# A change to a kernel

A Trainium2 kernel in raw Bass. Each change is traced through the code before it is run; then its result is given, and at the end why.

## The inputs

The reference program's inputs, by name, type and shape:

~~~text
L0_attn_X: float32 [4, 1024, 256]
L0_attn_Wq: float32 [256, 256]
L0_attn_Wk: float32 [256, 256]
L0_attn_Wv: float32 [256, 256]
L0_attn_Wo: float32 [256, 256]
L0_ffn_SU_ug: float32 [256]
L0_ffn_SU_dp: float32 [1024]
L0_ffn_Wscale_ug: float32 [2048]
L0_ffn_Wscale_dp: float32 [256]
L0_ffn_W_up: float32 [1024, 256]
L0_ffn_W_gate: float32 [1024, 256]
L0_ffn_W_down: float32 [256, 1024]
~~~

## The kernel

This version passes the check below. Parts that the changes do not touch are left out, as marked.

~~~python
import concourse.bass as bass
from concourse import mybir
from contextlib import ExitStack
F32 = mybir.dt.float32
F32R = mybir.dt.float32r
BF16 = mybir.dt.bfloat16
ALU = mybir.AluOpType
ACT = mybir.ActivationFunctionType
AX = mybir.AxisListType
P = 128
B, T, D, H, DH = (4, 1024, 256, 16, 16)
INTER = 1024
SCALE = DH ** (-0.5)
EPS = 1e-05
CH = 512
NTOK = B * T
NCHUNK = NTOK // CH
QC = T // CH
TPC = CH // P
DC = D // P
IB = INTER // P
TB = T // P
HG = 4
NG = H // HG
NU = B * NG
NPAIR = HG // 2
SLOT = 64
ROWS = 3 * DH
IMAGES = 2 * DH
VW = 2 * DH
HALF = DH // 2
NEG = -1e+30
LOWEST = -3e+38
SUMS = CH * H // P
LAST = NCHUNK - 1
TILES = []
# ... lines 37 to 40 left out
NT = len(TILES)
LOW_TILES = sum(i < TPC for i, _, _, _ in TILES)
STEPS = [(0, (0,)), (0, (1,)), (0, (2, 3))] + [(1, (j,)) for j in range(6)] + [(1, (6, 7))]
NS = len(STEPS)
# ... lines 45 to 47 left out
NDIAG = sum(diagonal(s) for s in range(NS))
DIAG_TO = [sum(diagonal(x) for x in range(s + 1)) for s in range(NS)]
def key_blocks(s):
    c, js = STEPS[s]
    at = 0
    for j in js:
        yield j, at, first(c, j), CH - first(c, j)
        at += CH - first(c, j)
WIDTH = [sum(b[3] for b in key_blocks(s)) for s in range(NS)]
# ... lines 57 to 59 left out
QUARTERS = 4
# ... lines 61 to 65 left out
ORDER = (3, 4, 5, 0, 6, 1, 7, 2)
FFN_ORDER = (4, 0, 1, 2, 3, 5, 6, 7)
NTH_FFN = {ch: n for n, ch in enumerate(FFN_ORDER)}
NEARLY = 3
PLACES = 4
# ... lines 71 to 82 left out
NUG, NW = (4, 6)
PART = 2 * INTER // NUG
UG_PARTS = (2, 0, 3, 1)
FOLDS = {(-1, 0): (0, 1), (0, 0): (2,), (0, 2): (3,), (1, 1): (4,), (1, 2): (5,)}
# ... lines 87 to 108 left out
NR = NS // 2
NROUND = NR * (NU + 1)
ROUND_TILES = 4
# ... lines 112 to 114 left out
PV_BANK = 7
LATE_HALVES = ((PV_BANK, slice(0, CH // 2)), (5, slice(CH // 2, CH)))
END = round_of(NU - 1, 0)
FIN = ((LAST - 1, slice(0, CH)), (LAST, slice(0, CH // 2)), (LAST, slice(CH // 2, CH)))
CHAIN = [{'load': -3, 'recip': -2, 'keep': -1, 'spread': 0, 'scale': 1, 'high': 2, 'low': 2, 'more': 3, 'piece': 4,
# ... lines 120 to 127 left out
for what, later in (('load', -2), ('recip', -1), ('keep', -1), ('spread', 0), ('scale', 1), ('high', 2), ('low', 2)):
    chain_at[END + later, what] = LAST - 1
for what, later in (('load', 1), ('recip', 1), ('keep', 2), ('spread', 2), ('scale', 2), ('high', 3), ('low', 3)):
    chain_at[END + later, what] = LAST
groups_of = lambda ch: NG - 1 if ch >= LAST - 1 else NG
rows_of = lambda ch, o: HG * DH * min(NG // DC, groups_of(ch) - NG // DC * o)
at = lambda z, what: chain_at.get((z, what))
todo = []
for n in range(NEARLY, NCHUNK):
# ... lines 137 to 139 left out
COST = {'turn': 0.45, 'gate': 1.4, 'up': 1.4, 'down': 1.4, 'piece': 1.4, 'rows': 0.2, 'divide': 1.0}
EARLY_COST = 5.6
FFN_END = NROUND - 2
MOST = 3
# ... lines 144 to 147 left out
for (z, what), ch in chain_at.items():
# ... lines 149 to 156 left out
for z in range(NROUND):
# ... lines 158 to 161 left out
    while todo and done + COST[todo[0][0]] / 2 <= budget + 1e-9 and len(jobs_at[z]) < MOST + (z < NR) + 1:
# ... lines 163 to 167 left out
        jobs_at[z].append(todo.pop(0))
assert not todo
for z in range(NROUND - 1):
    kind, n, ib, *_ = jobs_at[z][-1] if jobs_at[z] else ('', 0, 0)
# ... lines 172 to 176 left out
LAST_FEATURES = max(z for j, z in job_round.items() if j[0] in ('gate', 'up'))
PAIR_A, PAIR_B, PAIR_C = ((0, 1), (2, 3), (4, 5))
KEPT = 6
pair_of, bank_of, before_of = ({}, {}, {})
holder = {bank: None for bank in range(7)}
def give(what, banks):
    before_of[what] = [x for m, x in enumerate(holder[b] for b in banks) if x and x not in [holder[b] for b in banks[:m]]]
    for bank in banks:
        holder[bank] = what
kept_open = False
for z in range(NROUND):
# ... lines 188 to 202 left out
    for m, j in enumerate(jobs):
        if m == early:
            for what in tiles[2:]:
                give(what, pair_of[what])
        if turn_of(j) not in bank_of:
            if j[0] == 'down' or (j[:2] != ('piece', LAST - 1) and (m == 0 or (not now and m == 3)) and not ends_kept):
                bank = KEPT
            else:
                bank = spare[0]
                spare.reverse()
            assert bank != KEPT or not kept_open
            bank_of[turn_of(j)] = bank
            give(turn_of(j), (bank,))
        if j[0] == 'down':
            kept_open = not ends_turn(j)
    if not jobs and not now:
        for what in tiles[2:]:
            give(what, pair_of[what])
# ... lines 221 to 230 left out
HID_AT = 16512
WUG_AT = 69248
NA, NUP = (3, 2)
QK_LOADS = 8
class Shared:
    def __init__(self, nc, ctx):
        sb = lambda name, shape, dt=F32: ctx.enter_context(nc.sbuf_tensor(name, shape, dt))
        sem = lambda name: ctx.enter_context(nc.semaphore(name))
# ... lines 239 to 270 left out
def load_qk(eng, scr, q, k, v, half, done):
    b, g = divmod(v, NG)
    for which, dst, lead, tail in ((0, q, DH, 0), (1, k, 0, IMAGES)):
        for e in range(2):
            for row, n in ((SLOT * e + lead, IMAGES), (SLOT * e + tail, DH)):
                src = scr['qk'][which, b, half, 0:n, g, e, :, :]
                eng.dma_start(dst[row:row + n, half, :, :].bitcast(F32), src).then_inc(done, 16)
def ffn_features(pe, ps, sh, bank, ib, first_col, done):
    cols = slice(first_col + ib * P, first_col + (ib + 1) * P)
    terms = [(w, a, d) for d in range(DC)
             for w, a in ((sh.wug_hi, sh.xh), (sh.wug_hi, sh.xl), (sh.wug_lo, sh.xh))]
    for m, (w, a, d) in enumerate(terms):
        last = pe.matmul(ps[:, bank, :], w[:, d, cols], a[:, d, :], start=m == 0, stop=m == len(terms) - 1)
    last.then_inc(done, 1)
def ffn_down(pe, ps, sh, bank, n, o, q):
    per = IB // QUARTERS
    pe.wait_ge(sh.hl_ok, nth_hid(n, per * (q + 1)))
    cols = slice(o * P, (o + 1) * P)
    for ib in range(per * q, per * (q + 1)):
        for k, (w, h) in enumerate(((sh.wd_hi, sh.hid_hi), (sh.wd_hi, sh.hid_lo), (sh.wd_lo, sh.hid_hi))):
            last = pe.matmul(ps[:, bank, :], w[:, ib, cols], h[:, ib, :], start=ib == 0 and k == 0,
                             stop=ib == IB - 1 and k == 2)
    last.then_inc(sh.down_ok, 1)
def gate_tanh(act, ps, sh, bank, n, ib):
    m = nth_hid(n, ib)
    act.wait_ge(sh.gate_ok, m + 1)
    if m >= NA:
        act.wait_ge(sh.hl_ok, m - NA + 1)
    act.activation(sh.a_sb[:, m % NA, :], ps[:, bank, :], ACT.Tanh, scale=sh.half_gate[:, ib:ib + 1]).then_inc(sh.t_ok, 1)
def take_up(act, ps, sh, bank, n, ib):
    m = nth_hid(n, ib)
    act.wait_ge(sh.up_ok, m + 1)
    if m >= NUP:
        act.wait_ge(sh.hid_ok, m - NUP + 1)
    act.mul(sh.u_sb[:, m % NUP, :], ps[:, bank, :], sh.half_both[:, ib:ib + 1]).then_inc(sh.u_ok, 1)
def outer_tanh(act, ps, sh, bank, n, o):
    act.wait_ge(sh.down_ok, nth_down(n, o, QUARTERS - 1) + 1)
    if n:
        act.wait_ge(sh.y_out[o], 16 * n)
    act.activation(sh.y_sb[:, o, :], ps[:, bank, :], ACT.Tanh, scale=sh.half_down[:, o:o + 1]).then_inc(sh.ty_ok, 1)
def gated_part(dve, ps, sh, bank, n, ib):
    m = nth_hid(n, ib)
    dve.wait_ge(sh.t_ok, m + 1)
    dve.scalar_tensor_tensor(sh.a_sb[:, m % NA, :], sh.a_sb[:, m % NA, :], 1.0, ps[:, bank, :],
                             ALU.add, ALU.mult).then_inc(sh.a_ok, 1)
def outer_gate(dve, ps, sh, bank, n, o):
    dve.wait_ge(sh.ty_ok, DC * n + o + 1)
    dve.scalar_tensor_tensor(sh.y_sb[:, o, :], sh.y_sb[:, o, :], 1.0, ps[:, bank, :],
                             ALU.add, ALU.mult).then_inc(sh.y_ok, 1)
def hidden(pool, sh, n, ib):
    m = nth_hid(n, ib)
    pool.wait_ge(sh.a_ok, m + 1)
    pool.wait_ge(sh.u_ok, m + 1)
    pool.tensor_tensor(sh.a_sb[:, m % NA, :], sh.a_sb[:, m % NA, :], sh.u_sb[:, m % NUP, :],
                       op=ALU.mult).then_inc(sh.hid_ok, 1)
def wait_hidden(eng, sh, n, ib):
    eng.wait_ge(sh.hid_ok, nth_hid(n, ib) + 1)
    if n:
        eng.wait_ge(sh.down_ok, nth_down(n - 1, DC - 1, ib // 2) + 1)
def hidden_low(pool, sh, n, ib):
    m = nth_hid(n, ib)
    pool.wait_ge(sh.hh_ok, m + 1)
    pool.tensor_tensor(sh.hid_lo[:, ib, :], sh.a_sb[:, m % NA, :], sh.hid_hi[:, ib, :].bitcast(F32),
                       op=ALU.subtract).then_inc(sh.hl_ok, 1)
def store_gate(eng, scr, sh, n, o):
    eng.wait_ge(sh.y_ok, DC * n + o + 1)
    eng.dma_start(scr['gate'][FFN_ORDER[n], o], sh.y_sb[:, o, :]).then_inc(sh.y_out[o], 16)
def first_block(nc, ps, io, scr, sh):
# ... lines 339 to 341 left out
    with ctx:
        sb = lambda name, shape, dt=F32: ctx.enter_context(nc.sbuf_tensor(name, shape, dt))
        sem = lambda name: ctx.enter_context(nc.semaphore(name))
# ... lines 345 to 389 left out
            def load_x(k):
                eng.dma_start(x_sb[:, k % 2], x_d[ORDER[k]]).then_inc(x_in[k % 2], 16)
            def load_ug(i):
                src = io['wug'].rearrange('(c p) n -> p c n', p=P)
                part = UG_PARTS[i]
                eng.dma_start(wug[:, i], src[:, :, part * PART:(part + 1) * PART]).then_inc(ug_in[i], 16)
            def load_table(half):
                cols = slice(half * CH, (half + 1) * CH)
                eng.dma_start(table[:, :, cols], io['table'][:, :, cols]).then_inc(table_in[half], 16)
            def store_kinds(k, which):
                b, half = divmod(ORDER[k], QC)
                for n in range(4):
                    if n == 0:
                        eng.wait_ge(kind_hi_ok[which], k + 1)
                    if n == 2:
                        eng.wait_ge(kind_lo_ok[which], k + 1)
                    dst = scr['qk'][which, b, half, n * HALF:(n + 1) * HALF, :, :, :, :]
                    eng.dma_start(dst.rearrange('r g e x t -> (r g e x) t'),
                                  kinds[which][:, n, :].bitcast(F32)).then_inc(sh.qk_out[which], 16)
            def store_v(k, n):
                eng.wait_ge(v_taken, 2 * k + n + 1)
                b, half = divmod(ORDER[k], QC)
                dst = scr['v'][b, :, :, TPC * half + 2 * n:TPC * half + 2 * n + 2, :]
                eng.dma_start(dst.rearrange('g p t n -> p g (t n)'),
                              v_st[:, n].rearrange('p g t n -> p g (t n)')).then_inc(sh.v_out[n], 16)
# ... lines 415 to 445 left out
        def _(pool):
            def rsqrt(c):
                pool.wait_ge(var_ok, c + 1)
                pool.tensor_tensor(sh.rstd[:, ORDER[c], :], var_eps[:, :], minus_half[:, :], op=ALU.pow).then_inc(rstd_ok, 1)
                pool.wait_ge(rstd_ok, c + 1)
                pool.tensor_tensor(sh.shift_x[:, ORDER[c], :], minus_mean[:, c % 2, :], sh.rstd[:, ORDER[c], :],
                                   op=ALU.mult).then_inc(centred, 1)
            def rotate(c, which):
                pool.wait_ge(turned, 2 * c + which + 1)
                r = rot[which]
                pool.tensor_tensor(r[:, 0, 0, :], r[:, 0, 0, :], r[:, 0, 1, :], op=ALU.subtract)
                pool.tensor_tensor(r[:, 1, 0, :], r[:, 1, 0, :], r[:, 1, 1, :], op=ALU.add).then_inc(rot_ok[which], 1)
            def queries_low(c):
                pool.wait_ge(kind_hi_ok[0], c + 1)
                pool.wait_ge(rot_ok[0], c + 1)
                pool.tensor_tensor(kinds[0][:, 2:4, :], rot[0][:, :, 0, :], kinds[0][:, 0:2, :].bitcast(F32),
                                   op=ALU.subtract).then_inc(kind_lo_ok[0], 1)
            def fold_down(stage):
                step = 1 << stage
                pool.wait_ge(d_in, 16)
                if stage:
                    pool.wait_ge(d_fold, stage)
                src, dst = (wd[:, i].rearrange('p (a two b) n -> p a two b n', two=2, b=step)
                            for i in (stage % 2, 1 - stage % 2))
                for o, op in ((0, ALU.add), (1, ALU.subtract)):
                    last = pool.tensor_tensor(dst[:, :, o], src[:, :, 0], src[:, :, 1], op=op)
                last.then_inc(d_fold, 1)
# ... lines 473 to 490 left out
            DOWN_FOLDS = {(0, 0): (1,)}
# ... lines 492 to 527 left out
            def transposes(c):
                bank = pair_at['X', c]
                pe.wait_ge(xn_ok, c + 1)
                wait_banks(('X', c))
                for d in range(DC):
                    for t in range(TPC):
                        last = pe.transpose(ps[:, bank + d, t * P:(t + 1) * P], x_sb[:, c % 2, t, d * P:(d + 1) * P],
                                            sh.ident[:, :])
                last.then_inc(xt_ok, 1)
# ... lines 537 to 592 left out
            def folds(k, place):
                for i in folds_at(k, place):
                    fold_weights(i)
# ... lines 596 to 621 left out
        def _(act):
            def normalise(c):
                act.wait_ge(x_in[c % 2], 16 * (c // 2 + 1))
                act.wait_ge(centred, c + 1)
                for t in range(TPC):
                    last = act.activation(x_sb[:, c % 2, t, :], x_sb[:, c % 2, t, :], ACT.Identity,
                                          bias=sh.shift_x[:, ORDER[c], t:t + 1],
                                          scale=sh.rstd[:, ORDER[c], t:t + 1])
                last.then_inc(xn_ok, 1)
            def take_xh(c):
                bank = pair_at['X', c]
                act.wait_ge(xt_ok, c + 1)
                if c >= 2:
                    act.wait_ge(v_ok, 2 * (c - 1))
                if c >= 3 and c % 2:
                    act.wait_ge(sh.gate_ok, IB * (c - 1) // 2)
                    act.wait_ge(sh.up_ok, IB * (c - 1) // 2)
                act.copy(xh[c % 2][:, :, :], ps[:, bank:bank + 2, :]).then_inc(xh_ok, 1)
            def kinds_high(c, which):
                act.wait_ge(rot_ok[which], c + 1)
                if c:
                    act.wait_ge(sh.qk_out[which], 16 * 4 * c)
                act.copy(kinds[which][:, 0:2, :], rot[which][:, :, 0, :]).then_inc(kind_hi_ok[which], 1)
            def take_v(c, n):
                act.wait_ge(v_ok, 2 * c + n + 1)
                if c:
                    act.wait_ge(sh.v_out[n], 16 * c)
                act.copy(v_st[:, n], ps[:, pair_at['V', c] + n, :].rearrange(
                    'p (t g n) -> p g t n', t=2, g=NG)).then_inc(v_taken, 1)
# ... lines 651 to 677 left out
            def hidden_high(n, ib):
                wait_hidden(act, sh, n, ib)
                if n == 0:
                    act.wait_ge(prod, NW)
                act.copy(sh.hid_hi[:, ib, :], sh.a_sb[:, nth_hid(n, ib) % NA, :]).then_inc(sh.hh_ok, 1)
# ... lines 683 to 714 left out
        def _(dve):
# ... lines 716 to 731 left out
            def take_xl(c):
                bank = pair_at['X', c]
                dve.wait_ge(xh_ok, c + 1)
                dve.tensor_tensor(xl[c % 2][:, :, :], ps[:, bank:bank + 2, :], xh[c % 2][:, :, :].bitcast(F32),
                                  op=ALU.subtract).then_inc(xl_ok, 1)
            def turn(c, which):
                bank = pair_at['QK'[which], c]
                half = ORDER[c] % QC
                pos = slice(half * CH, (half + 1) * CH)
                dve.wait_ge(table_in[half], 16)
                dve.wait_ge(qk_ok, 2 * c + which + 1)
                if c:
                    dve.wait_ge(kind_lo_ok[which], c)
                dve.tensor_tensor(rot[which][:, 0], ps[:, bank:bank + 2, :], table[:, 0:2, pos], op=ALU.mult)
                dve.tensor_tensor(rot[which][:, 1], ps[:, bank:bank + 2, :], table[:, 1:3, pos],
                                  op=ALU.mult).then_inc(turned, 1)
            def kinds_low(c, which):
                dve.wait_ge(kind_hi_ok[which], c + 1)
                dve.tensor_tensor(kinds[which][:, 2:4, :], rot[which][:, :, 0, :], kinds[which][:, 0:2, :].bitcast(F32),
                                  op=ALU.subtract).then_inc(kind_lo_ok[which], 1)
            def fold_down_last():
                dve.wait_ge(d_fold, 2)
                src, dst = (wd[:, i].rearrange('p (a two b) n -> p a two b n', two=2, b=4) for i in range(2))
                for o, op in ((0, ALU.add), (1, ALU.subtract)):
                    last = dve.tensor_tensor(dst[:, :, o], src[:, :, 0], src[:, :, 1], op=op)
                last.then_inc(d_fold, 1)
            def weights_low(i):
                bank = pair_at['W', i]
                dve.wait_ge(w_hi, i + 1)
                if i < NUG:
                    for o in range(DC):
                        cols = slice(UG_PARTS[i] * PART, (UG_PARTS[i] + 1) * PART)
                        last = dve.scalar_tensor_tensor(sh.wug_lo[:, o, cols], ps[:, bank + o, :], su_ug_s[:, o:o + 1],
                                                        sh.wug_hi[:, o, cols].bitcast(F32), ALU.mult, ALU.subtract)
                else:
                    for k in range(4):
                        ib = 4 * (i - NUG) + k
                        last = dve.scalar_tensor_tensor(sh.wd_lo[:, ib, :], ps[:, bank + k // 2, k % 2 * D:(k % 2 + 1) * D],
                                                        su_dp_s[:, ib:ib + 1], sh.wd_hi[:, ib, :].bitcast(F32),
                                                        ALU.mult, ALU.subtract)
                last.then_inc(w_lo, 1)
            def weights_rest(part):
                cols = slice(0, 2 * D) if part == 0 else slice(2 * D, 3 * D)
                dve.wait_ge(wq_hi, part + 1)
                dve.tensor_tensor(wqkv_lo[:, :, cols], wqkv[:, :, cols], wqkv_hi[:, :, cols].bitcast(F32),
                                  op=ALU.subtract).then_inc(wq_ok, 1)
            def jobs(k, place):
                for j in jobs_in(k, place):
                    if j[0] == 'gate':
                        gated_part(dve, ps, sh, early_bank[j], *j[1:])
                    elif j[0] == 'down' and ends_turn(j):
                        outer_gate(dve, ps, sh, early_bank[turn_of(j)], *j[1:3])
                for i in folds_at(k, place):
                    weights_low(i)
# ... lines 786 to 793 left out
            dve.wait_ge(scale_ok, 3)
            dve.tensor_tensor(sh.half_both[:, :], sh.half_gate[:, :], ws_ug[:, 0:IB], op=ALU.mult).then_inc(scales_ok, 1)
            weights_rest(0)
            take_xl(0)
# ... lines 798 to 820 left out
def second_block(nc, ps, io, scr, sh):
# ... lines 822 to 825 left out
    with ctx:
        sb = lambda name, shape, dt=F32: ctx.enter_context(nc.sbuf_tensor(name, shape, dt))
        sem = lambda name: ctx.enter_context(nc.semaphore(name))
# ... lines 829 to 854 left out
        weights_low = sh.wug_lo[:, :, :].rearrange('p d (s n) -> p (d s) n', n=CH)
        spread_of = lambda ch: late(2) if ch == LAST else spread[:, :, :]
        heads_of = lambda ch: late(3) if ch == LAST else late(4) if ch == LAST - 1 else o_in[:, :, :]
        high_of = lambda ch: weights_low[:, DC:2 * DC, :] if ch == LAST else o_hi[:, :, :]
        low_of = lambda ch: weights_low[:, 2 * DC:3 * DC, :] if ch == LAST else o_lo[:, :, :]
# ... lines 860 to 865 left out
        res_of = lambda ch, o: spread[:, o, :] if ch == LAST else res[:, o, :]
        parts_of = lambda ch: ([(slice(0, P), slice(0, DC))] if ch < LAST - 1
                               else [(slice(0, rows_of(ch, o)), slice(o, o + 1)) for o in range(DC)])
        ones_set, wo_in, wo_high, wo_ok = (sem('ones1_set'), sem('wo_in'), sem('wo_high'), sem('wo_ok'))
# ... lines 870 to 876 left out
        x_in, xn_ok, xt_ok, xh_ok, xl_ok = (sem('xb_in'), sem('xbn_ok'), sem('xbt_ok'), sem('xbh_ok'), sem('xbl_ok'))
        sums_in, heads_in, spread_in, more_in, inv_out = (
            [sem(f'{name}{i}') for i in range(2)] for name in ('sums_in', 'heads_in', 'spread_in', 'more_in', 'inv_out'))
        inv_ok, scaled, high, low = (sem('inv_ok'), sem('scaled'), sem('o_high'), sem('o_low'))
        piece_ok, gated_ok, res_ok = (sem('piece_ok'), sem('gated_ok'), sem('res_ok'))
        res_out = [sem(f'res_out{o}') for o in range(DC)]
# ... lines 883 to 888 left out
        ups = lambda z: [j for j in jobs_at[z] if j[0] in ('gate', 'up') and z == pair_round(*j[1:])
                         and (j[0] == 'up' or ('up', *j[1:]) not in jobs_at[z])] if z >= 0 else [
                             j for j in jobs_in(LAST, PLACES - 1) if j[0] == 'up']
        nth_x = lambda n: n - NEARLY - 1
        def heads_stored(eng, u, c):
            b, g = divmod(u, NG)
            eng.wait_ge(o_out[c][b % 2], 16 * (NG * (b // 2) + g + 1))
        end_bank = lambda m, o: bank_of['piece', LAST, o, m] if m else bank_of['piece', LAST - 1, o]
        def add_last_x(eng, m, o):
            cols = FIN[m][1]
            eng.wait_ge(gated_ok, DC * (LAST + m - 1) + o + 1)
            eng.wait_ge(rest_in, 48)
            eng.tensor_tensor(res_of(LAST, o)[:, cols], res_of(LAST, o)[:, cols], x_of(LAST, o)[:, cols],
                              op=ALU.add).then_inc(last_ok[m - 1], 1)
        @block.sync
        def _(eng):
            def load_unit(v, half):
                if v >= 2:
                    eng.wait_ge(scored, NPAIR * nth_step(v - 2, 6 if half == 0 else NS - 1) + NPAIR)
                load_qk(eng, scr, q_s[v % 2], k_s[v % 2], v, half, sh.qk_in[v % 2][half])
            def load_v(v):
                if v:
                    eng.wait_ge(v_set, v)
                b, g = divmod(v, NG)
                eng.dma_start(v_raw[:, :, :], scr['v'][b, g]).then_inc(v_in, 16)
            def load_rows(v, c):
                eng.wait_ge(shift_ok, QC * v + c + 1)
                for e in range(2):
                    row = SLOT * e + ROWS
                    heads = slice(NPAIR * TPC * e, NPAIR * TPC * (e + 1))
                    eng.dma_start(q_s[v % 2][row:row + 1, c, :, :].bitcast(F32),
                                  shift[heads, v % 2, c, :].bitcast(F32)).then_inc(row_in[c][v % 2], 16)
            def store_heads(u, c):
                b, g = divmod(u, NG)
                eng.wait_ge(o_taken, QC * u + c + 1)
                eng.dma_start(scr['heads'][QC * b + c, g], o_raw[c][:, :]).then_inc(o_out[c][b % 2], 16)
            def load_x(n):
                if nth_x(n):
                    eng.wait_ge(xt_ok, DC * nth_x(n))
                eng.dma_start(x_sb[:, :, :], x_d[FFN_ORDER[n]]).then_inc(x_in, 16)
            def load_heads(ch):
# ... lines 930 to 940 left out
                for o in range(DC):
                    src = heads[NG // DC * o:min(NG // DC * (o + 1), n), :, 0:DH, :].rearrange('g h r n -> (g h) r n')
                    eng.dma_start(heads_of(ch)[0:rows_of(ch, o), o, :], src).then_inc(heads_in[ch % 2], 16)
            def keep_inverse(ch):
                eng.wait_ge(inv_ok, ch + 1)
                n = groups_of(ch)
                eng.dma_start(scr['inv'][ch, 0:HG * n].rearrange('h (k n) -> (h k) n', n=SUMS),
                              inverse[0:n * P // NG, ch % 2]).then_inc(inv_out[ch % 2], 16)
            def spread_inverse(ch):
                eng.wait_ge(inv_out[ch % 2], 16 * (ch // 2 + 1))
                if ch and ch != LAST:
                    eng.wait_ge(gated_ok, DC * ch)
                for o in range(DC):
                    heads = rows_of(ch, o) // DH
                    src = scr['inv'][ch, H // DC * o:H // DC * o + heads, :].rearrange('h (one n) -> h one n', one=1)
                    eng.dma_start(spread_of(ch)[0:rows_of(ch, o), o, :],
                                  src.to_broadcast([heads, DH, CH])).then_inc(spread_in[ch % 2], 16)
            def load_rest():
                eng.wait_ge(sh.gate_ok, IB * NCHUNK)
                eng.wait_ge(sh.up_ok, IB * NCHUNK)
                eng.wait_ge(xt_ok, DC * (nth_x(LAST) + 1))
                for o in range(DC):
                    eng.wait_ge(sh.y_out[o], 16 * LAST)
                eng.dma_start(rest[:, 0], scr['gate'][LAST - 1].rearrange('o p n -> p o n')).then_inc(rest_in, 16)
                eng.dma_start(x_sb[:, :, :].rearrange('p (o t) d -> p o (t d)', o=DC), xt_d[LAST - 1]).then_inc(rest_in, 16)
                eng.dma_start(rest[:, 1], xt_d[LAST]).then_inc(rest_in, 16)
            def load_more(ch):
                eng.wait_ge(scaled, ch + 1)
                eng.wait_ge(low, ch + 1)
                for o in range(DC):
                    eng.wait_ge(sh.y_out[o], 16 * (NTH_FFN[ch] + 1))
                eng.dma_start(spread_of(ch), scr['gate'][ch].rearrange('o p n -> p o n')).then_inc(more_in[ch % 2], 16)
                eng.dma_start(heads_of(ch), xt_d[ch]).then_inc(more_in[ch % 2], 16)
            def store_out(ch, o):
                eng.wait_ge(res_ok, DC * ch + o + 1)
                eng.dma_start(out_d[ch, o], res_of(ch, o)).then_inc(res_out[o], 16)
            def store_last(m, o):
                eng.wait_ge(last_ok[m - 1], o + 1)
                cols = FIN[m][1]
                eng.dma_start(out_d[LAST, o][:, cols], res_of(LAST, o)[:, cols]).then_inc(res_out[o], 16)
# ... lines 981 to 984 left out
            for z in range(NROUND):
# ... lines 986 to 1010 left out
                if z == LAST_FEATURES + 2:
                    load_rest()
                if at(z, 'load') is not None:
                    load_heads(at(z, 'load'))
                if at(z, 'keep') is not None:
                    keep_inverse(at(z, 'keep'))
                if at(z, 'spread') is not None and z != END:
                    spread_inverse(at(z, 'spread'))
                if at(z, 'more') is not None:
                    load_more(at(z, 'more'))
                if at(z, 'out') is not None:
                    for o in range(DC):
                        store_out(at(z, 'out'), o)
                if r == 0 and v >= 1:
                    load_rows(v - 1, 1)
# ... lines 1026 to 1043 left out
        def _(pool):
            def cut_ahead(u, s, p):
                if not diagonal(s):
                    return
                pool.wait_ge(exp_ok, NPAIR * nth_step(u, s) + p + 1)
# ... lines 1049 to 1057 left out
            def hidden_high(n, ib):
                wait_hidden(pool, sh, n, ib)
                pool.tensor_copy(sh.hid_hi[:, ib, :], sh.a_sb[:, nth_hid(n, ib) % NA, :]).then_inc(sh.hh_ok, 1)
            def take_values(v):
                pool.wait_ge(v_in, 16 * (v + 1))
                if v >= 2:
                    pool.wait_ge(pv_ok, NS * (v - 1))
                pool.tensor_copy(v_ones[v % 2][:, :, :, 0:DH],
                                 v_raw[:, :, :].rearrange('p t (h d) -> p t h d', d=DH)).then_inc(v_set, 1)
            def scale_heads(ch):
                pool.wait_ge(heads_in[ch % 2], 16 * DC * (ch // 2 + 1))
                pool.wait_ge(spread_in[ch % 2], 16 * DC * (ch // 2 + 1))
                for rows, o in parts_of(ch):
                    last = pool.tensor_tensor(heads_of(ch)[rows, o], heads_of(ch)[rows, o], spread_of(ch)[rows, o],
                                              op=ALU.mult)
                last.then_inc(scaled, 1)
            def low_part(ch):
                pool.wait_ge(high, ch + 1)
                pool.wait_ge(scaled, ch + 1)
                for rows, o in parts_of(ch):
                    last = pool.tensor_tensor(low_of(ch)[rows, o], heads_of(ch)[rows, o],
                                              high_of(ch)[rows, o].bitcast(F32), op=ALU.subtract)
                last.then_inc(low, 1)
            def add_x(ch, o):
                pool.wait_ge(gated_ok, DC * ch + o + 1)
                if ch == LAST - 1:
                    pool.wait_ge(rest_in, 48)
                else:
                    pool.wait_ge(more_in[ch % 2], 32 * (ch // 2 + 1))
                pool.tensor_tensor(res[:, o, :], res[:, o, :], x_of(ch, o), op=ALU.add).then_inc(res_ok, 1)
            def constants():
                pool.memset(q_s[1][:, :, :, :].bitcast(F32), 0.0)
                pool.memset(k_s[1][:, :, :, :].bitcast(F32), 1.0).then_inc(ones_set, 1)
                for i in range(2):
                    pool.memset(v_ones[i][:, :, :, :], 1.0)
                for which in range(2):
                    pool.wait_ge(sh.qk_out[which], 16 * 4 * NCHUNK)
                pool.memset(wo_end, 0.0).then_inc(zero_ok, 1)
                of_head = sh.ident[:, :].rearrange('p (h r) -> p h r', r=VW)[:, :, DH:DH + 1]
                pool.tensor_copy(to_rows[:, :].rearrange('p (h r) -> p h r', r=VW),
                                 of_head.to_broadcast([P, HG, VW])).then_inc(rows_ok, 1)
            for z in range(NROUND):
                v, r = divmod(z, NR)
                now = steps_at(z)
                if now:
                    for p in range(NPAIR):
                        cut_ahead(*now, p)
                for j in ups(z - 1):
                    hidden(pool, sh, *j[1:])
                    if z - 1 >= NR - 1:
                        hidden_high(*j[1:])
                if now:
                    cut_ahead(now[0], now[1] + 1, 0)
                for j in ups(z - 1):
                    hidden_low(pool, sh, *j[1:])
                if z == 0:
                    constants()
                if now:
                    cut_ahead(now[0], now[1] + 1, 1)
                if r == 2 and v < NU:
                    take_values(v)
                if at(z, 'low') is not None and at(z, 'low') < LAST:
                    low_part(at(z, 'low'))
                if at(z, 'scale') is not None:
                    scale_heads(at(z, 'scale'))
                if at(z, 'sum') is not None:
                    for o in range(DC):
                        add_x(at(z, 'sum'), o)
            for o in range(DC):
                add_x(LAST - 1, o)
            for o in range(DC):
                add_last_x(pool, 1, o)
        @block.tensor
        def _(pe):
            def wait_banks(what):
                for kind, n, m, *p in before_of[what]:
                    if kind == 'scores':
                        pe.wait_ge(exp_ok, NPAIR * nth_step(n, m) + p[0] + 1)
                    elif kind == 'tile':
                        pe.wait_ge(tile_read, nth_tile(n, m) + 1)
                    elif kind == 'turn':
                        pe.wait_ge(xl_ok, DC * nth_x(n) + m + 1)
                    elif kind == 'gate':
                        pe.wait_ge(sh.a_ok, nth_hid(n, m) + 1)
                    elif kind == 'up':
                        pe.wait_ge(sh.u_ok, nth_hid(n, m) + 1)
                    elif kind == 'down':
                        pe.wait_ge(sh.y_ok, DC * n + m + 1)
                    elif kind == 'piece':
                        pe.wait_ge(gated_ok, DC * n + m + 1)
                    elif kind == 'divide':
                        pe.wait_ge(divided, n - LAST + 2)
                    else:
                        pe.wait_ge(shift_ok, QC * n + m + 1)
            def max_tile(v, k):
                i, part, w, pairs = TILES[k]
                banks = pair_of['tile', v, k]
                q, keys = (q_s[v % 2], k_s[v % 2])
                if k in (0, LOW_TILES):
                    pe.wait_ge(sh.qk_in[v % 2][int(k > 0)], 16 * QK_LOADS * (v // 2 + 1))
                wait_banks(('tile', v, k))
                masked = len(pairs) == 2
                for n, p in enumerate(pairs):
                    for e in range(2):
                        rows = slice(SLOT * e, SLOT * e + ROWS)
                        last = pe.matmul(ps[:, banks[e], n * w:(n + 1) * w],
                                         q[rows, i // TPC, p, i % TPC * P:(i % TPC + 1) * P],
                                         keys[rows, part, p, 0:w], start=n == 0, stop=not masked)
                if masked:
                    for late in range(2):
# ... lines 1168 to 1209 left out
            def rows_up(v, c):
                wait_banks(('rows', v, c))
                if c == 0:
                    pe.wait_ge(tile_read, nth_tile(v, LOW_TILES))
                else:
                    pe.wait_ge(high_ok, v + 1)
                m = mx[:, v % 2, 0] if c == 0 else mx_high[:, v % 2]
                pe.transpose(ps[0:TPC * HG, bank_of['rows', v, c], 0:P], m.rearrange('p h t -> p (h t)'),
                             sh.ident[:, :]).then_inc(mt_ok, 1)
            def turn_x(n, d):
                wait_banks(('turn', n, d))
                pe.wait_ge(xn_ok, TPC * (nth_x(n) + 1))
                for t in range(TPC):
                    last = pe.transpose(ps[:, bank_of['turn', n, d], t * P:(t + 1) * P], x_sb[:, t, d * P:(d + 1) * P],
                                        sh.ident[:, :])
                last.then_inc(xt_ok, 1)
            def piece(ch, o, m=0):
# ... lines 1227 to 1231 left out
                pe.wait_ge(high, ch + 1)
                pe.wait_ge(low, ch + 1)
                if ch == 0:
                    pe.wait_ge(wo_ok, 1)
# ... lines 1236 to 1245 left out
            def end_piece(m, o):
                pe.wait_ge(fin_high, m + 1)
                pe.wait_ge(fin_low, m + 1)
                ch, queries = FIN[m]
                c = ch % QC
                cols = slice(o * P, (o + 1) * P)
                terms = ((end_hi, fin_hi), (end_lo, fin_hi), (end_hi, fin_lo))
                for n, (w, a) in enumerate(terms):
                    last = pe.matmul(ps[:, end_bank(m, o), queries], w[:, cols], a[:, c, queries], start=False,
                                     stop=n == len(terms) - 1)
                last.then_inc(piece_ok, 1)
            def sums_to_rows(m):
                ch, queries = FIN[m]
                wait_banks(('divide', ch, m))
                pe.wait_ge(o_taken, QC * (NU - 1) + m + 1)
                pe.wait_ge(rows_ok, 1)
                pe.matmul(ps[:, bank_of['divide', ch, m], queries], to_rows[:, :], o_raw[ch % QC][:, queries], start=True,
                          stop=True).then_inc(sums_ok, 1)
# ... lines 1264 to 1284 left out
            for z in range(NROUND):
# ... lines 1286 to 1299 left out
                if now:
                    scores(u, s + 1, 0)
                    if not tiles:
                        scores(u, s + 1, 1)
                    for t in tiles[2:3]:
                        max_tile(*t)
                for m, j in enumerate(jobs_at[z]):
                    if not now and m == len(jobs_at[z]) // 2:
                        for t in tiles[2:]:
                            max_tile(*t)
# ... lines 1310 to 1329 left out
        def _(act):
            def exponentials(u, s, p):
                w = WIDTH[s]
                n = nth_step(u, s)
                act.wait_ge(scored, NPAIR * n + p + 1)
                if n >= 2:
                    act.wait_ge(pv_ok, n - 1)
                bank = pair_of['scores', u, s, p][0]
                act.activation(probs[:, n % 2, p, :, 0:w], ps[:, bank:bank + 2, 0:w], ACT.Exp,
                               scale=SCALE).then_inc(exp_ok, 1)
            def take_shift(v, c):
                act.wait_ge(mt_ok, QC * v + c + 1)
                if v >= 2:
                    act.wait_ge(row_in[c][v % 2], 32 * (v // 2))
                act.mul(shift[:, v % 2, c, :], ps[0:TPC * HG, bank_of['rows', v, c], 0:P], -1.0).then_inc(shift_ok, 1)
            def normalise(n, t):
                if t == 0:
                    act.wait_ge(x_in, 16 * (nth_x(n) + 1))
                act.activation(x_sb[:, t, :], x_sb[:, t, :], ACT.Identity, bias=sh.shift_x[:, FFN_ORDER[n], t:t + 1],
                               scale=sh.rstd[:, FFN_ORDER[n], t:t + 1]).then_inc(xn_ok, 1)
            def normalise_at(z):
                for n in range(NEARLY + 1, NCHUNK):
                    for t in range(TPC):
                        if z == max(1, job_round['turn', n, 0] - TPC + t):
                            normalise(n, t)
            def take_xh(n, d):
                act.wait_ge(xt_ok, DC * nth_x(n) + d + 1)
                act.wait_ge(sh.gate_ok, IB * n)
                act.wait_ge(sh.up_ok, IB * n)
                act.copy(sh.xh[:, d, :], ps[:, bank_of['turn', n, d], :]).then_inc(xh_ok, 1)
            def hidden_high(n, ib):
                wait_hidden(act, sh, n, ib)
                act.copy(sh.hid_hi[:, ib, :], sh.a_sb[:, nth_hid(n, ib) % NA, :]).then_inc(sh.hh_ok, 1)
            def take_last_heads():
                act.wait_ge(pv_ok, NS * NU)
                act.copy(o_raw[1][:, FIN[2][1]], ps[:, LATE_HALVES[1][0], FIN[2][1]]).then_inc(o_taken, 1)
            def take_heads(u, c):
                act.wait_ge(pv_ok, NS * u + (C0_STEPS if c == 0 else NS))
                if u:
                    heads_stored(act, u - 1, c)
                act.copy(o_raw[c][:, :], ps[:, PV_BANK, :]).then_inc(o_taken, 1)
            def high_part(ch):
                act.wait_ge(scaled, ch + 1)
                act.copy(high_of(ch), heads_of(ch)).then_inc(high, 1)
            def end_high(m):
                ch, queries = FIN[m]
                act.wait_ge(divided, m + 1)
                act.copy(fin_hi[:, ch % QC, queries], o_raw[ch % QC][:, queries]).then_inc(fin_high, 1)
            def job(j):
                kind, n, m = turn_of(j)
                if kind == 'rows':
                    take_shift(n, m)
                elif kind == 'turn':
                    take_xh(n, m)
                elif kind == 'gate':
                    gate_tanh(act, ps, sh, bank_of[j], n, m)
                elif kind == 'up':
                    take_up(act, ps, sh, bank_of[j], n, m)
                elif kind == 'down' and ends_turn(j):
                    outer_tanh(act, ps, sh, bank_of['down', n, m], n, m)
            for z in range(NROUND):
# ... lines 1391 to 1397 left out
                if r == 0 and u >= 1:
                    take_heads(u - 1, 1)
                if at(z, 'high') is not None and at(z, 'high') < LAST - 1:
                    high_part(at(z, 'high'))
                if z < NR:
                    normalise_at(z)
# ... lines 1404 to 1423 left out
        def _(dve):
# ... lines 1425 to 1434 left out
                        part_of = ps[:, banks[e], 0:w]
                        last = dve.tensor_tensor_reduce(part_of, part_of, sh.tri[:, CH - w:CH], 1.0, LOWEST,
                                                        ALU.add, ALU.max, mx[:, v % 2, kind, h, i % TPC:i % TPC + 1])
                else:
                    n = len(pairs)
                    out = mx[:, v % 2, kind, :, i % TPC].rearrange('p (e x) -> p e x', e=2)
                    last = dve.tensor_reduce(out[:, :, pairs[0]:pairs[0] + n],
                                             ps[:, banks[0]:banks[0] + 2, 0:n * w].rearrange('p e (x k) -> p e x k', x=n),
                                             axis=AX.X, op=ALU.max)
                last.then_inc(tile_read, 1)
                if k == NT - 1:
                    dve.wait_ge(tile_read, nth_tile(v, k) + 1)
                    dve.tensor_tensor(mx_high[:, v % 2], mx[:, v % 2, 1], mx[:, v % 2, 2],
                                      op=ALU.max).then_inc(high_ok, 1)
            def take_xl(n, d):
                dve.wait_ge(xh_ok, DC * nth_x(n) + d + 1)
                dve.tensor_tensor(sh.xl[:, d, :], ps[:, bank_of['turn', n, d], :], sh.xh[:, d, :].bitcast(F32),
                                  op=ALU.subtract).then_inc(xl_ok, 1)
            def invert(ch):
                dve.wait_ge(sums_in[ch % 2], 16 * (ch // 2 + 1))
                if ch >= 2:
                    dve.wait_ge(inv_out[ch % 2], 16 * (ch // 2))
                rows = slice(0, groups_of(ch) * P // NG)
                dve.reciprocal(inverse[rows, ch % 2], sums[rows, ch % 2]).then_inc(inv_ok, 1)
            def gate_piece(ch, o):
                dve.wait_ge(piece_ok, DC * ch + o + 1)
                if ch == LAST - 1:
                    dve.wait_ge(rest_in, 48)
                else:
                    dve.wait_ge(more_in[ch % 2], 32 * (ch // 2 + 1))
                if ch:
                    dve.wait_ge(res_out[o], 16 * ch)
                dve.scalar_tensor_tensor(res_of(ch, o), ps[:, bank_of['piece', ch, o], :], sh.half_down[:, o:o + 1],
                                         gate_of(ch, o), ALU.mult, ALU.mult).then_inc(gated_ok, 1)
            def gate_last(m, o):
                cols = FIN[m][1]
                dve.wait_ge(piece_ok, DC * (LAST + m - 1) + o + 1)
                dve.wait_ge(rest_in, 48)
                dve.wait_ge(sh.y_ok, DC * NCHUNK)
                dve.scalar_tensor_tensor(res_of(LAST, o)[:, cols], ps[:, end_bank(m, o), cols],
                                         sh.half_down[:, o:o + 1], gate_of(LAST, o)[:, cols], ALU.mult,
                                         ALU.mult).then_inc(gated_ok, 1)
            def high_part(ch):
                dve.wait_ge(scaled, ch + 1)
                if ch == LAST - 1:
                    dve.wait_ge(piece_ok, DC * ch)
                for rows, o in parts_of(ch):
                    last = dve.tensor_copy(high_of(ch)[rows, o], heads_of(ch)[rows, o])
                last.then_inc(high, 1)
            def low_part(ch):
                dve.wait_ge(high, ch + 1)
                dve.wait_ge(scaled, ch + 1)
                for rows, o in parts_of(ch):
                    last = dve.tensor_tensor(low_of(ch)[rows, o], heads_of(ch)[rows, o],
                                             high_of(ch)[rows, o].bitcast(F32), op=ALU.subtract)
                last.then_inc(low, 1)
            def take_heads(m):
                ch, queries = FIN[m]
                dve.wait_ge(pv_ok, NS * (NU - 1) + (C0_STEPS if m == 0 else NS - 1))
                heads_stored(dve, NU - 2, ch % QC)
                dve.tensor_copy(o_raw[ch % QC][:, queries], ps[:, PV_BANK, queries]).then_inc(o_taken, 1)
            def divide(m):
                ch, queries = FIN[m]
                of_rows = ps[:, bank_of['divide', ch, m], queries]
                dve.wait_ge(sums_ok, m + 1)
                dve.reciprocal(of_rows, of_rows).then_inc(inverted, 1)
                dve.wait_ge(inverted, m + 1)
                heads = o_raw[ch % QC][:, queries]
                dve.tensor_tensor(heads, heads, of_rows, op=ALU.mult).then_inc(divided, 1)
            def end_high(m):
                ch, queries = FIN[m]
                dve.wait_ge(divided, m + 1)
                dve.tensor_copy(fin_hi[:, ch % QC, queries], o_raw[ch % QC][:, queries]).then_inc(fin_high, 1)
            def end_low(m):
                ch, queries = FIN[m]
                dve.wait_ge(fin_high, m + 1)
                dve.wait_ge(divided, m + 1)
                dve.tensor_tensor(fin_lo[:, ch % QC, queries], o_raw[ch % QC][:, queries],
                                  fin_hi[:, ch % QC, queries].bitcast(F32), op=ALU.subtract).then_inc(fin_low, 1)
            def job(j):
                kind, n, m = turn_of(j)
                if kind == 'turn':
                    take_xl(n, m)
                elif kind == 'gate':
                    gated_part(dve, ps, sh, bank_of[j], n, m)
                elif kind == 'down' and ends_turn(j):
                    outer_gate(dve, ps, sh, bank_of['down', n, m], n, m)
                elif kind == 'piece' and n < LAST - 1:
                    gate_piece(n, m)
                elif kind == 'divide':
                    divide(0)
            for z in range(NROUND):
                tiles = tiles_at(z)
                jobs = jobs_at[z]
                ahead = 3 if steps_at(z) else 2
                early = len(jobs) if steps_at(z) else len(jobs) // 2
                for t in tiles[:ahead]:
                    read_tile(*t)
                if z == END + 2:
                    take_heads(0)
                    invert(LAST)
                    high_part(LAST - 1)
                for j in jobs[:early]:
                    job(j)
                for t in tiles[ahead:]:
                    read_tile(*t)
                for j in jobs[early:]:
                    job(j)
                if z == NR - 1:
                    dve.wait_ge(wo_high, 1)
                    dve.tensor_tensor(wo_lo[:, :, :], wo, wo_hi[:, :, :].bitcast(F32), op=ALU.subtract)
                    dve.tensor_tensor(end_lo[:, :], wo_end, end_hi[:, :].bitcast(F32), op=ALU.subtract).then_inc(wo_ok, 1)
                if at(z, 'recip') is not None and at(z, 'recip') < LAST:
                    invert(at(z, 'recip'))
                if z == END + 3:
                    end_high(0)
                    end_low(0)
                    high_part(LAST)
                    low_part(LAST)
            take_heads(1)
            for o in range(DC):
                gate_piece(LAST - 1, o)
            divide(1)
            divide(2)
            end_low(1)
            end_low(2)
            for m in (1, 2):
                for o in range(DC):
                    gate_last(m, o)
            for o in range(DC):
                add_last_x(dve, 2, o)
def build(nc, io):
    scr = {
        'qk': nc.dram_tensor('scr_qk', (2, B, QC, IMAGES, NG, 2, NPAIR, CH), F32).ap(),
        'v': nc.dram_tensor('scr_v', (B, NG, P, TB, HG * DH), F32).ap(),
        'gate': nc.dram_tensor('scr_gate', (NCHUNK, DC, P, CH), F32).ap(),
        'heads': nc.dram_tensor('scr_heads', (NCHUNK, NG, P, CH), F32).ap(),
        'inv': nc.dram_tensor('scr_inv', (NCHUNK, H, CH), F32).ap(),
    }
    with nc.psum_tensor('ps', [P, 8, CH], F32) as ps:
        with ExitStack() as ctx:
            sh = Shared(nc, ctx)
            first_block(nc, ps, io, scr, sh)
            second_block(nc, ps, io, scr, sh)
def kernel(L0_attn_X, L0_attn_Wq, L0_attn_Wk, L0_attn_Wv, L0_attn_Wo, L0_ffn_SU_ug, L0_ffn_SU_dp, L0_ffn_Wscale_ug,
           L0_ffn_Wscale_dp, L0_ffn_W_up, L0_ffn_W_gate, L0_ffn_W_down):
    import numpy as np
    import concourse.bacc as bacc
    from concourse.bass_utils import run_bass_kernel_spmd
    lay = lambda a: np.ascontiguousarray(np.asarray(a))
    columns = lambda v: lay(np.asarray(v).reshape(-1, P).T)
    x = lay(L0_attn_X).reshape(NTOK, D)
    had = np.ones((1, 1), np.float32)
    while had.shape[0] < P:
        had = np.block([[had, had], [had, -had]])
    theta = np.float32(10000.0) ** (np.float32(-2.0) * np.arange(DH // 2, dtype=np.float32) / np.float32(DH))
    angles = np.arange(T, dtype=np.float32)[:, None] * theta[None, :].astype(np.float32)
    cos, sin = (np.tile(f(angles).astype(np.float32).T, (H, 1)) for f in (np.cos, np.sin))
    order = np.arange(P).reshape(NG, NPAIR, 2, DH // 2).transpose(3, 0, 2, 1).ravel()
    cos, sin = (a[order] for a in (cos, sin))
# ... lines 1595 to 1608 left out
    io = {n: nc.dram_tensor('in_' + n, a.shape, mybir.dt.from_np(a.dtype), kind='ExternalInput').ap()
          for n, a in arrays.items()}
    io['out'] = nc.dram_tensor('out_t', (D, NTOK), F32, kind='ExternalOutput').ap()
# ... lines 1612 to 1615 left out
~~~

## The check

Each version is built for the chip and then run in the instruction-level simulator with its race detector on. The run must end, and the outputs must be finite and agree with the reference within bounds. A version can fail by a data race, a semaphore race, a deadlock, NaN or inf, wrong values, a read of memory that it has not written, or a refusal by the build. The simulator fills memory that was never written with NaN and refuses most reads of bytes that still belong to an earlier tile.

## Change 1, to the kernel above

~~~diff
--- before.py
+++ after.py
@@ -1118,7 +1118,7 @@
                     take_values(v)
                 if at(z, 'low') is not None and at(z, 'low') < LAST:
                     low_part(at(z, 'low'))
-                if at(z, 'scale') is not None:
+                if at(z, 'scale') is not None and at(z, 'scale') < LAST:
                     scale_heads(at(z, 'scale'))
                 if at(z, 'sum') is not None:
                     for o in range(DC):
@@ -1474,6 +1474,13 @@
                 dve.scalar_tensor_tensor(res_of(LAST, o)[:, cols], ps[:, end_bank(m, o), cols],
                                          sh.half_down[:, o:o + 1], gate_of(LAST, o)[:, cols], ALU.mult,
                                          ALU.mult).then_inc(gated_ok, 1)
+            def scale_heads(ch):
+                dve.wait_ge(heads_in[ch % 2], 16 * DC * (ch // 2 + 1))
+                dve.wait_ge(spread_in[ch % 2], 16 * DC * (ch // 2 + 1))
+                for rows, o in parts_of(ch):
+                    last = dve.tensor_tensor(heads_of(ch)[rows, o], heads_of(ch)[rows, o], spread_of(ch)[rows, o],
+                                             op=ALU.mult)
+                last.then_inc(scaled, 1)
             def high_part(ch):
                 dve.wait_ge(scaled, ch + 1)
                 if ch == LAST - 1:
@@ -1482,6 +1489,7 @@
                     last = dve.tensor_copy(high_of(ch)[rows, o], heads_of(ch)[rows, o])
                 last.then_inc(high, 1)
             def low_part(ch):
+                dve.wait_ge(low, ch)
                 dve.wait_ge(high, ch + 1)
                 dve.wait_ge(scaled, ch + 1)
                 for rows, o in parts_of(ch):
@@ -1549,6 +1557,7 @@
                 if z == END + 3:
                     end_high(0)
                     end_low(0)
+                    scale_heads(LAST)
                     high_part(LAST)
                     low_part(LAST)
             take_heads(1)
~~~

### Trace

1. The hunks in order.
   - Pool loop: `scale_heads` now runs only for `at(z, 'scale') < LAST`, so chunk 7 leaves the Pool queue. It touches `scaled`, `heads_of(7)` and `spread_of(7)`.
   - DVE: a new `scale_heads(ch)` waits on `heads_in` and `spread_in`, multiplies in place and increments `scaled`.
   - DVE `low_part`: new `dve.wait_ge(low, ch)`.
   - DVE loop at `z == END + 3`: `scale_heads(LAST)` sits between `end_low(0)` and `high_part(LAST)`.

2. Values of `scaled`. Pool now increments for chunks 0..6, giving 7. DVE adds the eighth. The first DVE wait of interest is `high_part(LAST - 1)` at END+2, `dve.wait_ge(scaled, 7)`. Could the DVE increment help satisfy some wait for 7 or less? It is issued at END+3, behind that wait on the in-order DVE queue, so all seven Pool increments have landed. Pool's own `low_part(6)` waits for 7, which the seven Pool increments alone supply. ACT's `high_part` covers chunks below 6, and no printed chain entry gives `load_more` for 6 or 7. The early values keep one source.

3. Values of `low`. Pool `low_part(6)` at END+2 makes 7; DVE `low_part(7)` makes 8. Formerly the wait `scaled >= 8` put DVE behind Pool's scale of 7, which was queued after Pool's low part of 6. That edge is gone. Can DVE's increment arrive first, letting PE's `pe.wait_ge(low, 7)` for piece 6 pass on the wrong one? The added `dve.wait_ge(low, ch)` with ch = 7 precedes the subtract and its increment. That closes it.

4. Operands. `rows_of(7, 0)` = 4*16*min(2, 3) = 128 and `rows_of(7, 1)` = 64*min(2, 1) = 64. `parts_of(7)` gives (0:128, 0:1) and (0:64, 1:2). Both tensor inputs and the output start at partition 0 and are [rows, 1, 512]. Output aliases input 0 element for element. The Trainium skill's vector page says two SBUF inputs in different start quadrants are the hazard; here they share quadrant 0, and `tensor_tensor` has no 2-port mode, so no split access is involved.

5. Input data. `heads_in[1]` is raised by chunks 1, 3, 5, 7, two DMAs of 16 each: 4*32 = 128. The wait is 16*2*(7//2+1) = 128. `spread_in[1]` counts the same way. Each wait asks for the complete total, so none of the DMA data can be partial; the skill's DMA page warns that only the full count means landed, and this is the full count. Is the load guarded from the older contents of `late(2)` and `late(3)`? `load_heads` and `late` are partly or wholly unseen, but their issue point is untouched, and DVE now takes its order directly from those DMAs rather than through Pool.

6. Same-engine read after write. The skill's vector page says a DVE read of a just-written tile needs a semaphore. `scale_heads(7)` puts `then_inc(scaled, 1)` on its last instruction; `high_part(7)` begins `dve.wait_ge(scaled, 8)`, and `low_part(7)` waits on both `high >= 8` and `scaled >= 8`. The queue is strict FIFO, so the first multiply has finished before the last one signals. Both read `heads_of(7)` only after the scaling.

7. Orders that DVE lost. `high_of(7)` and `low_of(7)` lie in `wug_lo`, last read by the feature matmuls. DVE still comes behind `heads_in` and `spread_in`, and behind `scaled >= 7` and `low >= 7` from Pool. `gate_last` later writes `spread`, which Pool read as `spread_of(6)` in scaling chunk 6; `scaled >= 7` covers that read. Pool's reads of `late(4)` and writes of `o_lo` are covered by `low >= 7`. No printed access relied on Pool's chunk 7 scaling alone.

8. Could this cycle? At END+2 DVE issues `take_heads(0)`, `invert(7)`, then `high_part(6)`. Sync's `keep_inverse(7)` needs `inv_ok` = 8, supplied there; `spread_inverse(7)` needs `inv_out[1]` = 64 and skips the `gated_ok` wait since `ch != LAST` is false. Pool `low_part(6)` needs `high` = 7, from DVE at END+2. So at END+3 every new wait of DVE has its source in earlier rounds, and none of those sources asks for `scaled` = 8, `high` = 8 or `low` = 8. PE piece 7 waits for both 8s, produced by the two DVE parts. Pool's tail only waits for `gated_ok`, `rest_in` and its own inputs, so losing a job cannot strand it. The change moves work off the queue without a back edge.

9. Scope. `heads_in`, `spread_in`, `scaled`, `parts_of`, `heads_of` and `spread_of` are names of `second_block`, visible to the DVE function. DVE `low_part` has one caller, for LAST, so the new wait never meets ch = 0..6.

10. Weighing: no printed fault stands. The riskiest new access is DVE's in-place multiply of `heads_of(7)`, closed by its two waits for 128 and by `wait_ge(scaled, 8)` before the reads; the riskiest count is `low`, closed by `dve.wait_ge(low, ch)`. The remaining doubt is in the unseen `late` and `load_heads`. The forecast is a pass.

Verdict before the run: it passes the check (chance of passing: 90 in 100).

### Result

The version passed the check.

## Why change 1 passed

A near version failed with a semaphore race:

~~~text
SemaphoreRace: DVE (I-11290) increments semaphore 207:o_low from 7 to 8 and is not ordered after PE (I-8649)'s wait for it >= 7, which can be met by Pool (I-3970) (incremented it to 7) and also by this update: on hardware the wait may pass after either.
~~~

From that version to this one:

~~~diff
--- before.py
+++ after.py
@@ -1490,4 +1490,5 @@
                 last.then_inc(high, 1)
             def low_part(ch):
+                dve.wait_ge(low, ch)
                 dve.wait_ge(high, ch + 1)
                 dve.wait_ge(scaled, ch + 1)
~~~

The weakest place is the count `low`. Pool raises it to 7 in `low_part(6)`, and DVE raises it to 8 in `low_part(LAST)`. PE's `piece` waits with `pe.wait_ge(low, ch + 1)`, which is 7 for chunk 6.

Before the change, DVE's wait for `scaled` >= 8 ordered it after Pool's `scale_heads(7)`. That instruction stands behind Pool's `low_part(6)` wait and subtract, but with the scaling on DVE this edge is gone. The near version shows the effect. DVE's increment of `o_low` from 7 to 8 could also meet PE's wait for 7, since nothing ordered it after Pool's increment or after PE's wait. PE could then read `o_lo` before Pool had finished.

The line `dve.wait_ge(low, ch)`, with `ch` = 7, makes DVE's increment follow Pool's, so only Pool can bring the count to 7. This rule comes from the message together with the code.

`scaled` needs no new line. DVE's `high_part(LAST - 1)` at `END + 2` already waits for 7 before the DVE increment at `END + 3`. The moved multiply keeps both DMA waits, and `dve.wait_ge(scaled, ch + 1)` stands before its results are read. The skill's vector page asks for such a semaphore between dependent DVE instructions.

On a chip. No chip run of this version is shown, and a pass in the simulator leaves that open.

The trace in hindsight. The forecast was right. Step 3 decided it: it found the lost order between the increments of `low` to 7 and to 8, named PE's wait for 7, and closed the gap with the added line. Step 2 correctly found the matching protection for `scaled`. Recounted: `rows_of` gives 128 and 64, and both DMA waits are 128. Steps 5 and 7 rested partly on the left-out `load_heads` and `late`. The pass settles, in the simulator only, that their unseen lines leave no fault that the check reports.

To carry over. When one increment of a counting semaphore moves to another engine, check every semaphore that the new engine increments later. Each such increment must still follow either the previous engine's last one or the waits for a lower count that it could otherwise meet, including where the old order came only through the moved instruction's position in its queue.
